# Shorter start-up and first-chunk handover: gate rounding moved to GpSimd, w_down scales turned through the token banks, and chunk 0's token rates computed inside chunk 1

A Trainium2 kernel in raw Bass, reviewed for correctness before it was run.

## The reference

~~~python
import numpy as np
import jax
import jax.numpy as jnp
def _softmax(x, axis=-1):
    return jax.nn.softmax(x, axis=axis)
def _gelu(x):
    return jax.nn.gelu(x, approximate=True)
def _silu(x):
    return jax.nn.silu(x)
def _sigmoid(x):
    return jax.nn.sigmoid(x)
def _layernorm(x, axis=-1, eps=1e-05):
    m = jnp.mean(x, axis=axis, keepdims=True)
    v = jnp.var(x, axis=axis, keepdims=True)
    return (x - m) / jnp.sqrt(v + eps)
def _scatter_add(tgt, idx, src, axis=0):
    return tgt.at[idx].add(src)
def _segment_sum(src, seg, n):
    return jax.ops.segment_sum(src, seg, n)
kernel_name = 'mk_adaln_ffn_d1_seqx_r8_f404a4'
def setup_inputs(seed: int=0):
    np.random.seed(seed)
    _w = jnp.asarray
    def _rec_inputs():
        import jax
        import jax.numpy as jnp
        _rk = jax.random.key(seed)
        x = -0.000125 + 0.9999 * jax.random.normal(jax.random.fold_in(_rk, 1), (128, 32, 512), jnp.float32)
        _lenS = 32 - jax.random.randint(jax.random.fold_in(_rk, 7), (128,), 0, max(1, 32 // 4) + 1, jnp.int32)
        _lenS2 = 32 - jax.random.randint(jax.random.fold_in(_rk, 8), (128,), 0, max(1, 32 // 4) + 1, jnp.int32)
        cond_128 = 0.0061147 + 1.02565 * jax.random.normal(jax.random.fold_in(_rk, 11), (128, 128), jnp.float32)
        fside_S_0 = -0.022604 + 0.987366 * jax.random.normal(jax.random.fold_in(_rk, 12), (32,), jnp.float32)
        return (x, cond_128, fside_S_0)
    x, cond_128, fside_S_0 = _rec_inputs()
    def _L0_cond_setup():
        import jax, jax.numpy as jnp
        import numpy as np
        from jax import lax
        N, C_IN, L = (32, 32, 512)
        C_OUT, K, GROUPS = (32, 9, 4)
        C_DIM, PAD, STRIDE = (128, 4, 1)
        key = jax.random.key(seed)
        k1, k2, k3, k4, k5 = jax.random.split(key, 5)
        x = jax.random.normal(k1, (N, C_IN, L), dtype=jnp.float32)
        c = jax.random.normal(k2, (N, C_DIM), dtype=jnp.float32)
        weight = jax.random.normal(k3, (C_OUT, C_IN // GROUPS, K), dtype=jnp.float32)
        c_weight = jax.random.normal(k4, (C_OUT, C_DIM), dtype=jnp.float32)
        bias = jax.random.normal(k5, (C_OUT,), dtype=jnp.float32)
        return {'x': x, 'c': c, 'weight': weight, 'c_weight': c_weight, 'bias': bias}
    _L0_cond_all = _L0_cond_setup()
    _L0_cond_in = {k: v for k, v in _L0_cond_all.items() if k in ('weight', 'c_weight')}
    del _L0_cond_all
    def _L0_ffn_setup():
        import jax, jax.numpy as jnp
        import numpy as np
        HIDDEN = 512
        INTER = 1376
        B, S = (2, 256)
        QMAX = 127.0
        def fake_quant(t, axis):
            s = jnp.max(jnp.abs(t), axis=axis, keepdims=True) / QMAX
            s = jnp.maximum(s, 1e-08)
            q = jnp.clip(jnp.round(t / s), -QMAX - 1.0, QMAX) * s
            return t + jax.lax.stop_gradient(q - t)
        def qlinear(x, w):
            xq = fake_quant(x, axis=-1)
            wq = fake_quant(w, axis=1)
            return jnp.einsum('bsh,oh->bso', xq, wq)
        key = jax.random.key(seed)
        k0, k1, k2, k3 = jax.random.split(key, 4)
        x = jax.random.normal(k0, (B, S, HIDDEN), dtype=jnp.float32)
        sc_h = 1.0 / np.sqrt(HIDDEN)
        sc_i = 1.0 / np.sqrt(INTER)
        w_gate = jax.random.normal(k1, (INTER, HIDDEN), dtype=jnp.float32) * sc_h
        w_up = jax.random.normal(k2, (INTER, HIDDEN), dtype=jnp.float32) * sc_h
        w_down = jax.random.normal(k3, (HIDDEN, INTER), dtype=jnp.float32) * sc_i
        return {'x': x, 'w_gate': w_gate, 'w_up': w_up, 'w_down': w_down}
    _L0_ffn_all = _L0_ffn_setup()
    _L0_ffn_in = {k: v for k, v in _L0_ffn_all.items() if k in ('w_gate', 'w_up', 'w_down')}
    del _L0_ffn_all
    return {'x': x, 'cond_128': cond_128, 'fside_S_0': fside_S_0, 'L0_cond_weight': _L0_cond_in['weight'], 'L0_cond_c_weight': _L0_cond_in['c_weight'], 'L0_ffn_w_gate': _L0_ffn_in['w_gate'], 'L0_ffn_w_up': _L0_ffn_in['w_up'], 'L0_ffn_w_down': _L0_ffn_in['w_down']}
def reference(x, cond_128, fside_S_0, L0_cond_weight, L0_cond_c_weight, L0_ffn_w_gate, L0_ffn_w_up, L0_ffn_w_down):
    import jax
    import jax.numpy as jnp
    def _L0_cond_ref(x, c, weight, c_weight, bias):
        import jax, jax.numpy as jnp
        import numpy as np
        from jax import lax
        N, C_IN, L = (32, 32, 512)
        C_OUT, K, GROUPS = (32, 9, 4)
        C_DIM, PAD, STRIDE = (128, 4, 1)
        out = lax.conv_general_dilated(x, weight, window_strides=(STRIDE,), padding=[(PAD, PAD)], dimension_numbers=('NCH', 'OIH', 'NCH'), feature_group_count=GROUPS)
        ctx = jnp.einsum('nd,od->no', c, c_weight)
        out = out + ctx[:, :, None] + bias[None, :, None]
        return out
    def _L0_ffn_ref(x, w_gate, w_up, w_down):
        import jax, jax.numpy as jnp
        import numpy as np
        HIDDEN = 512
        INTER = 1376
        B, S = (2, 256)
        QMAX = 127.0
        def fake_quant(t, axis):
            s = jnp.max(jnp.abs(t), axis=axis, keepdims=True) / QMAX
            s = jnp.maximum(s, 1e-08)
            q = jnp.clip(jnp.round(t / s), -QMAX - 1.0, QMAX) * s
            return t + jax.lax.stop_gradient(q - t)
        def qlinear(x, w):
            xq = fake_quant(x, axis=-1)
            wq = fake_quant(w, axis=1)
            return jnp.einsum('bsh,oh->bso', xq, wq)
        gate = qlinear(x, w_gate)
        up = qlinear(x, w_up)
        h = jax.nn.silu(gate) * up
        return qlinear(h, w_down)
    x = x + _L0_ffn_ref(_L0_cond_ref(x, cond_128, L0_cond_weight, L0_cond_c_weight, fside_S_0), L0_ffn_w_gate, L0_ffn_w_up, L0_ffn_w_down)
    return x
_drawn_inputs = setup_inputs
def setup_inputs(seed=0):
    import zlib
    import numpy as np
    out = dict(_drawn_inputs(seed))
    spreads = {}
    factors = {}
    for name, (base, spread) in spreads.items():
        noise = np.random.default_rng([zlib.crc32(name.encode()), seed]).standard_normal(out[name].shape)
        drawn = base * np.exp(spread * noise) if base else spread * noise
        out[name] = jnp.asarray(drawn.astype(out[name].dtype))
    for name, factor in factors.items():
        out[name] = (out[name] * factor).astype(out[name].dtype)
    return out
~~~

## The kernel before

This version passed the check below.

Parts that the change does not touch are left out, as marked.

~~~python
from contextlib import ExitStack
import concourse.bass as bass
from concourse import mybir
ALU = mybir.AluOpType
ACT = mybir.ActivationFunctionType
F32 = mybir.dt.float32
BF16 = mybir.dt.bfloat16
AX_X = mybir.AxisListType.X
P = 128
QMAX = 127.0
SMALLEST_SCALE = 1e-8
MAGIC = 12582912.0
PAD = 4
def adaln_ffn(nc, x, x_blocks, cond_t, bias, taps_wide, ctx_w_t, w_gate_up, w_down, out):
    N, C, L = x.shape
    BLOCK = 4 * PAD
    CI = P // BLOCK
    K = PAD * 2 + 1
    GROUPS = C // CI
    INTER = w_gate_up.shape[0]
    assert N == P and CI == 8 and L == 512
    KT = L // P
    JT = -(-INTER // P)
    TAIL = INTER - (JT - 1) * P
    REACH = BLOCK + 2 * PAD
    BLOCKS = x_blocks.shape[2]
    SPAN = 512 // CI
    SPANS = L // SPAN
    PER_SPAN = SPAN // BLOCK
    LEAST = 16
    LEFT = LEAST - 2 * PAD
    WIDTH = LEFT + REACH
    SLOTS = GROUPS * SPANS
    assert BLOCKS == L // BLOCK + 1 and taps_wide.shape == (CI, C * WIDTH + BLOCK - 1)
    CT = 4
    CHUNK = CT * P
    CHUNKS = C * N // CHUNK
    TPG = CI * P
    with ExitStack() as ctx:
        def sb(name, shape, dt=F32):
            return ctx.enter_context(nc.sbuf_tensor(name, shape, dt))
        def sem(name):
            return ctx.enter_context(nc.semaphore(name))
# ... lines 44 to 47 left out
        ACT_TILES = 7
        MAX_A, MAX_B, PLACES = 4, 8, JT + 2
        TOP, RATES = MAX_A, MAX_B
# ... lines 51 to 54 left out
        slab0 = sb("slab0", [P, BLOCKS * N])
        down_out = sb("down_out", [P, 2, L])
        xo_mem = sb("xo_mem", [P, CT * L])
        toeplitz = sb("toeplitz", [P, GROUPS, CI, WIDTH])
        ident = sb("ident", [P, P])
        ident_bf = sb("ident_bf", [P, P], BF16)
        cond_sb = sb("cond_sb", [P, N])
        ctx_w_sb = sb("ctx_w_sb", [P, C])
        bias_sb = sb("bias_sb", [P, C])
        shift = sb("shift", [P, C])
        gu_max = sb("gu_max", [P, JT, 2])
        gu_scale = sb("gu_scale", [P, JT, 2])
        gu_inv = sb("gu_inv", [P, JT, 2])
        d_max = sb("d_max", [P, KT])
# ... lines 69 to 91 left out
        yq = xo_mem[:, :].bitcast(BF16).rearrange("p (c l) -> p c l", c=CI)
        xo = xo_mem[:, :].rearrange("p (c l) -> p c l", c=CT)
        banks = [ctx.enter_context(nc.psum_tensor(f"bank{i}", [P, 512], F32)) for i in range(8)]
        conv_bank = banks[0:4]
        w_bank, xq_bank = banks[4:6], banks[6:8]
        gate_bank, up_bank, down_bank = banks[0:3], banks[3:6], banks[6:8]
        max_bank, rate_bank = gate_bank[2], up_bank[2]
        last_bank = [down_bank[0], down_bank[1], gate_bank[0], up_bank[0]]
        last_out = [down_out[:, 0, :], down_out[:, 1, :], sg[0], sg[1]]
        def halves(bank):
            return bank[:, :].bitcast(BF16)
        small_in = sem("small_in")
        taps_in = sem("taps_in")
# ... lines 105 to 118 left out
        yq_ready = sem("yq_ready")
        xq_turned = sem("xq_turned")
        xq_copied = sem("xq_copied")
        gu_max_ready = sem("gu_max_ready")
        gu_scale_ready = sem("gu_scale_ready")
        gu_inv_ready = sem("gu_inv_ready")
        w_rounded = sem("w_rounded")
        wq_ready = sem("wq_ready")
        w_turned = sem("w_turned")
        w_copied = sem("w_copied")
        d_max_ready = sem("d_max_ready")
        d_scale_ready = sem("d_scale_ready")
        d_inv_ready = sem("d_inv_ready")
# ... lines 132 to 159 left out
        GATE_UP_SLOTS = [0, 1, 2, 4, 5, 6, 8, 9, 10, 12, 13]
        DOWN_SLOTS = [18, 21, 24, 27]
        ROUND, CONVERT, TURN, COPY = 1, 2, 3, 4
        def weights_at(slots, q, lag):
            return slots.index(q - lag) if q - lag in slots else None
        ROUND_SLOTS = [[SPANS * (g + 1) + 3 * c // 4 for c in range(CI)] for g in range(GROUPS)]
        def channels_at(q, lag):
            return [(g, c) for g in range(GROUPS) for c in range(CI) if ROUND_SLOTS[g][c] + lag == q]
        XQ_USES = []
        for g in range(GROUPS):
            first = SPANS * (g + 1)
            XQ_USES += [(first + 2, "scales", g, 0), (first + 3, "scales", g, 1)]
            XQ_USES += [(first + at, "tokens", g, p) for p, at in enumerate((5, 6, 8, 9))]
        XQ_PER_GROUP = len(XQ_USES) // GROUPS
        def xq_uses_at(q, lag):
            return [n for n, use in enumerate(XQ_USES) if use[0] + lag == q]
        W_USES = JT + 2 * KT + 1
        LAST = CHUNKS - 1
        POOL_RATES = [j for j in range(JT) if j % 3 == 0 and j]
        DVE_RATES = [j for j in range(JT) if j not in POOL_RATES]
        ACT_CONVERTS, DVE_CONVERTS = list(range(0, JT, 2)), list(range(1, JT, 2))
        def rows(j):
            return P if j < JT - 1 else TAIL
        def place(j):
# ... lines 184 to 186 left out
        def _(sp):
            def load_slab(g, n):
# ... lines 189 to 191 left out
                blocks = slice(half, BLOCKS) if n else slice(0, half)
                sp.dma_start(slabs[g % 2][:, blocks, :], x_blocks[g, :, blocks, :]).then_inc(slab_in[g % 2][n], 16)
            def load_w(j):
                if j >= 4:
                    sp.wait_ge(wq_ready, j - 3)
                r = rows(j)
                sp.dma_start(w_in[0:r, j % 4, :, :], w_gate_up[P * j:P * j + r, :, :]).then_inc(w_tile_in[j % 4], 16)
            first = PER_SPAN * 2 + 1
            sp.dma_start(slabs[0][:, 0:first, :], x_blocks[0, :, 0:first, :]).then_inc(first_blocks_in, 16)
            load_w(0)
            sp.dma_start(slabs[0][:, first:BLOCKS // 2 + 1, :], x_blocks[0, :, first:BLOCKS // 2 + 1, :])\
# ... lines 203 to 230 left out
            def stored_then_load(c, t):
                sp.wait_ge(stored[t], 16 * (c + 1))
                load_residual(c + 1, t)
            sp.wait_ge(xq_turned, len(XQ_USES))
            for t in range(CT):
                load_residual(0, t)
# ... lines 237 to 251 left out
        def _(pool):
            pool.memset(ident[:, :], 0.0).then_inc(ident_step, 1)
            pool.memset(ident_bf[:, :], 0.0).then_inc(ident_step, 1)
            pool.wait_ge(ident_step, 2)
            for m in (ident, ident_bf):
                pool.affine_select(out=m[:, :], in_=m[:, :], compare_op=ALU.not_equal, fill=1.0, base=0,
                                   pattern=[[-1, P]], channel_multiplier=1).then_inc(ident_step, 1)
            def convert_gate_up(j):
                r = rows(j)
                pool.wait_ge(w_rounded, 2 * (j + 1))
                if j >= 2:
                    pool.wait_ge(w_turned, j - 1)
                pool.tensor_scalar(wq[0:r, j % 2, :, :], w_in[0:r, j % 4, :, :], -MAGIC, 1.0, ALU.add,
                                   ALU.mult).then_inc(wq_ready, 1)
            def convert_down(o):
                pool.wait_ge(d_rounded, o + 1)
                pool.wait_ge(w_turned, JT + 2 * o)
                pool.tensor_scalar(wdq, wd_in[:, o, :], -MAGIC, 1.0, ALU.add, ALU.mult).then_inc(wdq_ready, 1)
            def convert_y(g, c):
                n = CI * g + c
                pool.wait_ge(y_rounded, n + 1)
                if g:
                    pool.wait_ge(xq_turned, XQ_PER_GROUP * (g - 1) + 2 + c // 2 + 1)
                pool.tensor_scalar(yq[:, c, :], y[g % 2][:, c, :], -MAGIC, 1.0, ALU.add, ALU.mult)\
                    .then_inc(yq_ready, 1)
            for q in range(SLOTS + SPANS):
                for g, c in channels_at(q, 1):
                    convert_y(g, c)
                j = weights_at(GATE_UP_SLOTS, q, CONVERT)
                if j is not None:
                    convert_gate_up(j)
                o = weights_at(DOWN_SLOTS, q, CONVERT)
                if o is not None:
                    convert_down(o)
            def add_residual(c, t):
                pool.wait_ge(residual_in[t], 16 * (c + 1))
                pool.wait_ge(down_scaled, CT * c + t + 1)
                pool.tensor_tensor(xo[:, t, :], xo[:, t, :], down_out[:, t % 2, :], ALU.add).then_inc(out_ready, 1)
            def quantise(c, u):
                pool.wait_ge(rate_row_ready, c + 1)
                for j in range(JT):
                    r = rows(j)
                    hj = h[u][0:r, place(j), :]
                    pool.tensor_tensor(hj, hj, h[u][0:r, RATES, :], ALU.mult).then_inc(h_rated, 1)
                    if j == 1 and not (isinstance(c, int) and c < 1):
                        add_residual(c - 1, CT - 1)
                if not (isinstance(c, int) and c < 2):
                    pool.wait_ge(down_done, CT * (c - 1))
                for j in range(ACT_TILES, JT):
                    r = rows(j)
                    pool.wait_ge(h_rounded, JT * c + j + 1)
                    pool.sem_inc(rounded_seen, 1)
                    pool.tensor_scalar(hq[0:r, u, j, :], h[u][0:r, place(j), :], -MAGIC, 1.0, ALU.add,
                                       ALU.mult).then_inc(hq_last_ready, 1)
            def stage(c, u):
                for t in range(CT - 1):
# ... lines 308 to 315 left out
            for t in range(CT - 1):
                add_residual(LAST - 1, t)
            pool.wait_ge(rate_row_ready, LAST + 1)
            for n, j in enumerate(POOL_RATES):
                hj = h[1][:, place(j), :]
                pool.tensor_tensor(hj, hj, h[1][:, RATES, :], ALU.mult).then_inc(h_rated, 1)
                if n == 0:
                    add_residual(LAST - 1, CT - 1)
            for t in range(2):
                add_residual(LAST, t)
        @block.scalar
        def _(act):
            act.dma_start(toeplitz[:, :, :, :].rearrange("p g c o -> p (g c o)"),
                          bass.AP(taps_wide.tensor, 0, [[taps_wide.shape[1], CI], [1, BLOCK], [1, C * WIDTH]]))\
                .then_inc(taps_in, 16)
            act.dma_start(cond_sb[:, :], cond_t).then_inc(small_in, 16)
            act.dma_start(ctx_w_sb[:, :], ctx_w_t).then_inc(small_in, 16)
            act.dma_start(bias_sb[:, :], bias.partition_broadcast(P)).then_inc(small_in, 16)
            def round_gate_up(j):
                r = rows(j)
                act.wait_ge(gu_inv_ready, j + 1)
                for m in range(2):
                    wj = w_in[0:r, j % 4, m, :]
                    act.activation(wj, wj, ACT.Copy, bias=MAGIC, scale=gu_inv[0:r, j, m:m + 1]).then_inc(w_rounded, 1)
            def round_down(o):
                act.wait_ge(d_inv_ready, o + 1)
                act.activation(wd_in[:, o, :], wd_in[:, o, :], ACT.Copy, bias=MAGIC, scale=d_inv[:, o:o + 1])\
                    .then_inc(d_rounded, 1)
            def round_y(g, c):
                yc = y[g % 2][:, c, :]
# ... lines 346 to 348 left out
            def copy_gate_up(j):
                r = rows(j)
                act.wait_ge(w_turned, j + 1)
                src = halves(w_bank[j % 2]).rearrange("p (m k r) -> p m k r", m=2, k=KT)
                act.activation(wgu_t[:, :, :, P * j:P * j + r].rearrange("p m k r -> p (m k) r"),
                               src[:, :, :, 0:r].rearrange("p m k r -> p (m k) r"), ACT.Copy).then_inc(w_copied, 1)
            def copy_down(o):
                cols = slice(P * o, P * (o + 1))
                n = JT + 2 * o
                act.wait_ge(w_turned, n + 1)
                act.activation(wd_t[:, 0:8, cols],
                               halves(w_bank[n % 2]).rearrange("p (j r) -> p j r", j=8), ACT.Copy).then_inc(w_copied, 1)
                act.wait_ge(w_turned, n + 2)
                rest = halves(w_bank[(n + 1) % 2]).rearrange("p (j r) -> p j r", j=8)
                act.activation(wd_t[:, 8:JT - 1, cols], rest[:, 0:JT - 9, :], ACT.Copy)
                act.activation(wd_t[0:TAIL, JT - 1, cols], rest[0:TAIL, JT - 9, :], ACT.Copy).then_inc(w_copied, 1)
            def copy_down_scales():
                act.wait_ge(w_turned, W_USES)
                act.activation(wd_scale_row[:, :], w_bank[(W_USES - 1) % 2][:, :], ACT.Copy).then_inc(w_copied, 1)
            def copy_xq(n):
                _, kind, g, p = XQ_USES[n]
                act.wait_ge(xq_turned, n + 1)
                bank = xq_bank[n % 2]
                if kind == "scales":
                    at = TPG * g + 512 * p
                    act.activation(x_scale_row[:, at:at + 512], bank[:, :], ACT.Copy).then_inc(xq_copied, 1)
                else:
                    at = TPG * g + 2 * P * p
                    act.activation(xq_t[:, :, at:at + 2 * P], halves(bank).rearrange("p (k t) -> p k t", k=KT),
                                   ACT.Copy).then_inc(xq_copied, 1)
            for q in range(SLOTS):
                for n in xq_uses_at(q, 1):
                    copy_xq(n)
# ... lines 382 to 385 left out
                if o is not None:
                    copy_down(o)
                for g, c in channels_at(q, 0):
                    round_y(g, c)
                j = weights_at(GATE_UP_SLOTS, q, ROUND)
                if j is not None:
                    round_gate_up(j)
                o = weights_at(DOWN_SLOTS, q, ROUND)
                if o is not None:
                    round_down(o)
            copy_down_scales()
            def silu(c, u, j):
                r = rows(j)
                s = sg[j % 3][0:r, :]
                act.wait_ge(gate_scaled, JT * c + j + 1)
                act.activation(s, s, ACT.Silu, scale=gu_scale[0:r, j, 0:1]).then_inc(silu_done, 1)
            def round_h(c, u, j):
                r = rows(j)
                hj = h[u][0:r, place(j), :]
                act.wait_ge(h_rated, JT * c + j + 1)
                act.activation(hj, hj, ACT.Copy, bias=MAGIC).then_inc(h_rounded, 1)
            def convert_h(c, u, j):
                r = rows(j)
                if j == 0 and not (isinstance(c, int) and c < 2):
                    act.wait_ge(down_done, CT * (c - 1))
                act.wait_ge(h_rounded, JT * c + j + 1)
                act.activation(hq[0:r, u, j, :], h[u][0:r, place(j), :], ACT.Copy, bias=-MAGIC).then_inc(hq_ready, 1)
            def copy_rates(c, u):
                act.wait_ge(rate_turned, c + 1)
                act.activation(h[u][:, RATES, :], rate_bank[:, :], ACT.Copy).then_inc(rate_row_ready, 1)
            def stage(c, u):
                last = 0
                for j in range(JT):
                    silu(c, u, j)
                    upto = min(j + 1 + max(0, (j - 2) // 2), JT)
                    for i in range(last, upto):
                        round_h(c - 1, 1 - u, i)
                        if 0 < i <= ACT_TILES:
                            convert_h(c - 1, 1 - u, i - 1)
                    last = upto
                copy_rates(c, u)
            for j in range(JT):
                silu(0, 0, j)
                for n in xq_uses_at(SLOTS + j, 1):
                    copy_xq(n)
                for g, c in channels_at(SLOTS + j, 0):
                    round_y(g, c)
            copy_rates(0, 0)
            stage(1, 1)
            with act.Fori(0, (CHUNKS - 2) // 2) as k:
                stage(2 * k + 2, 0)
                stage(2 * k + 3, 1)
            def convert_last(n, j):
                r = rows(j)
                if n == 0:
                    act.wait_ge(down_done, CT * (LAST - 1))
                act.wait_ge(h_rounded, JT * LAST + j + 1)
                act.activation(hq[0:r, 1, j, :], h[1][0:r, place(j), :], ACT.Copy, bias=-MAGIC).then_inc(hq_ready, 1)
            for j in range(JT):
                r = rows(j)
# ... lines 446 to 449 left out
                hj = h[1][0:r, place(j), :]
                act.activation(hj, hj, ACT.Copy, bias=MAGIC).then_inc(h_rounded, 1)
                if j in ACT_CONVERTS:
                    convert_last(ACT_CONVERTS.index(j), j)
        @block.vector
        def _(dve):
            def scale_of(top, scale, top_ready, scale_ready, n):
                dve.wait_ge(top_ready, n)
                dve.tensor_scalar(scale, top, 1.0 / QMAX, SMALLEST_SCALE, ALU.mult, ALU.max).then_inc(scale_ready, 1)
            def inverse_of(scale, inv, scale_ready, inv_ready, n):
                dve.wait_ge(scale_ready, n)
                dve.reciprocal(inv, scale).then_inc(inv_ready, 1)
            def weights(q, step):
                if q in GATE_UP_SLOTS:
# ... lines 464 to 473 left out
                elif q in DOWN_SLOTS:
                    o = DOWN_SLOTS.index(q)
                    if step == 0:
                        dve.wait_ge(wd_tile_in[o], 16)
                        dve.tensor_reduce(d_max[:, o:o + 1], wd_in[:, o, :], AX_X, ALU.max,
                                          apply_absolute_value=True).then_inc(d_max_ready, 1)
                    elif step == 1:
                        scale_of(d_max[:, o:o + 1], d_scale[:, o:o + 1], d_max_ready, d_scale_ready, o + 1)
                    else:
                        inverse_of(d_scale[:, o:o + 1], d_inv[:, o:o + 1], d_scale_ready, d_inv_ready, o + 1)
            def add_shift(q):
                g, i = divmod(q, SPANS)
                if i == 0 and g >= 2:
                    dve.wait_ge(yq_ready, CI * (g - 1))
                dve.wait_ge(conv_done, q + 1)
                dve.tensor_tensor(y[g % 2][:, :, SPAN * i:SPAN * (i + 1)],
                                  conv_bank[q % 4][:, :].rearrange("p (c l) -> p c l", c=CI),
                                  shift[:, CI * g:CI * (g + 1)].unsqueeze(2).broadcast_to([P, CI, SPAN]),
                                  ALU.add).then_inc(y_ready, 1)
            def fold_y(q):
                g, i = divmod(q, SPANS)
                dve.wait_ge(y_ready, q + 1)
                dve.tensor_reduce(y_part[:, g % 2, :, i // 2:i // 2 + 1], y[g % 2][:, :, SPAN * (i - 1):SPAN * (i + 1)],
                                  AX_X, ALU.max, apply_absolute_value=True).then_inc(y_part_ready, 1)
                if i == SPANS - 1:
                    cols = slice(CI * g, CI * (g + 1))
                    dve.wait_ge(y_part_ready, SPANS // 2 * (g + 1))
                    dve.tensor_reduce(y_max[:, g % 2, :], y_part[:, g % 2, :, :], AX_X, ALU.max).then_inc(y_max_ready, 1)
                    scale_of(y_max[:, g % 2, :], x_scale[:, cols], y_max_ready, x_scale_ready, g + 1)
                    inverse_of(x_scale[:, cols], x_inv[:, cols], x_scale_ready, x_inv_ready, g + 1)
            for q in range(SLOTS):
                if q == 0:
                    weights(q, 0)
                    dve.wait_ge(small_in, 48)
                    dve.wait_ge(ctx_done, 1)
                    dve.tensor_tensor(shift[:, :], xq_bank[0][:, 0:C], bias_sb[:, :], ALU.add).then_inc(shift_ready, 1)
                    weights(q, 1)
                    dve.wait_ge(shift_ready, 1)
                    weights(q, 2)
                    add_shift(q)
# ... lines 514 to 520 left out
            def scale_gate(c, u, j):
                r = rows(j)
                if not (isinstance(c, int) and c == 0 and j < 3):
                    dve.wait_ge(h_ready, JT * c + j - (2 if j > 2 else 1))
                dve.wait_ge(gate_done, JT * c + j + 1)
                dve.tensor_tensor(sg[j % 3][0:r, :], gate_bank[j % 3][0:r, :],
                                  x_scale_row[0:r, bass.ds(c * CHUNK, CHUNK)], ALU.mult).then_inc(gate_scaled, 1)
            def multiply_up(c, u, j):
                r = rows(j)
                dve.wait_ge(up_done, JT * c + j + 1)
                dve.wait_ge(silu_done, JT * c + j + 1)
                dve.scalar_tensor_tensor(h[u][0:r, place(j), :], up_bank[j % 3][0:r, :], gu_scale[0:r, j, 1:2],
                                         sg[j % 3][0:r, :], ALU.mult, ALU.mult).then_inc(h_ready, 1)
            def fold_max(c, u, n, j, first, last, to):
                dve.wait_ge(h_ready, JT * c + j + 1)
                if n:
                    dve.wait_ge(max_part, 3 * c + n)
                dve.tensor_reduce(h[u][:, to, :], h[u][:, first:last + 1, :].rearrange("p j t -> p t j"), AX_X,
                                  ALU.max, apply_absolute_value=True).then_inc(max_part, 1)
            def gate_up_stage(c, u):
                scale_gate(c, u, 0)
                for j in range(1, JT):
                    scale_gate(c, u, j)
                    if j == 1 and not (isinstance(c, int) and c < 2):
                        dve.wait_ge(hq_ready, ACT_TILES * (c - 1))
                        dve.wait_ge(hq_last_ready, (JT - ACT_TILES) * (c - 1))
                    multiply_up(c, u, j - 1)
                    if j == 5:
                        fold_max(c, u, 0, 3, 0, MAX_A - 1, MAX_A)
                    if j == 8:
                        fold_max(c, u, 1, 6, MAX_A, MAX_B - 1, MAX_B)
            def last_fold(c, u):
                fold_max(c, u, 2, JT - 1, MAX_B, PLACES - 1, TOP)
            def token_rates(c, u):
                token_scale = x_scale[:, bass.ds(CT * c, CT)]
                dve.wait_ge(max_turned, c + 1)
                dve.tensor_reduce(h_max[:, u, :], max_bank[:, :].rearrange("p (t s) -> p t s", t=CT), AX_X,
                                  ALU.max).then_inc(h_max_ready, 1)
                dve.wait_ge(h_max_ready, c + 1)
                dve.tensor_tensor(h_top[:, u, :], h_max[:, u, :], token_scale, ALU.mult).then_inc(h_step, 1)
                dve.wait_ge(h_step, 3 * c + 1)
                dve.tensor_scalar(h_scale[:, u, :], h_top[:, u, :], 1.0 / QMAX, SMALLEST_SCALE, ALU.mult,
                                  ALU.max).then_inc(h_step, 1)
                dve.wait_ge(h_step, 3 * c + 2)
                dve.reciprocal(h_inv[:, u, :], h_scale[:, u, :]).then_inc(h_step, 1)
                dve.wait_ge(h_step, 3 * c + 3)
                dve.tensor_tensor(h_rate[:, u, :], h_inv[:, u, :], token_scale, ALU.mult).then_inc(rate_ready, 1)
            def scale_down(c, u, t):
                if not (isinstance(c, int) and c == 0 and t < 2):
                    dve.wait_ge(out_ready, CT * c + t - 1)
                dve.wait_ge(down_done, CT * c + t + 1)
                dve.scalar_tensor_tensor(down_out[:, t % 2, :], down_bank[t % 2][:, :], h_scale[:, u, t:t + 1],
                                         wd_scale_row[:, :], ALU.mult, ALU.mult).then_inc(down_scaled, 1)
            def stage(c, u):
                gate_up_stage(c, u)
# ... lines 576 to 580 left out
                for t in range(2, CT):
                    scale_down(c - 1, 1 - u, t)
            dve.wait_ge(yq_ready, CI * (GROUPS - 1))
            dve.wait_ge(w_turned, W_USES)
            for b in range(2):
                dve.memset(h[b][TAIL:P, PLACES - 1, :], 0.0).then_inc(tail_zero, 1)
            dve.wait_ge(tail_zero, 2)
            gate_up_stage(0, 0)
            multiply_up(0, 0, JT - 1)
            last_fold(0, 0)
            token_rates(0, 0)
            dve.wait_ge(yq_ready, CI * GROUPS)
            stage(1, 1)
            with dve.Fori(0, (CHUNKS - 2) // 2) as k:
                stage(2 * k + 2, 0)
                stage(2 * k + 3, 1)
            dve.wait_ge(rate_row_ready, CHUNKS)
            dve.wait_ge(down_done, CT * (LAST - 1))
            def convert_last(n, j):
                r = rows(j)
                dve.wait_ge(h_rounded, JT * LAST + j + 1)
                dve.tensor_scalar(hq[0:r, 1, j, :], h[1][0:r, place(j), :], -MAGIC, 1.0, ALU.add,
                                  ALU.mult).then_inc(hq_ready_dve, 1)
            converted = 0
            for n, j in enumerate(DVE_RATES):
                r = rows(j)
                hj = h[1][0:r, place(j), :]
                dve.tensor_tensor(hj, hj, h[1][0:r, RATES, :], ALU.mult).then_inc(h_rated_dve, 1)
                if converted < len(DVE_CONVERTS) and DVE_CONVERTS[converted] <= j - 3:
                    convert_last(converted, DVE_CONVERTS[converted])
# ... lines 611 to 613 left out
            for t in range(CT):
# ... lines 615 to 617 left out
                dve.scalar_tensor_tensor(last_out[t], last_bank[t][:, :], h_scale[:, 1, t:t + 1],
                                         wd_scale_row[:, :], ALU.mult, ALU.mult).then_inc(down_scaled, 1)
            for t in range(2, CT):
                dve.wait_ge(down_scaled, CT * LAST + t + 1)
# ... lines 622 to 624 left out
        def _(pe):
            def conv_span(q):
# ... lines 627 to 636 left out
                for b in range(PER_SPAN + 1):
# ... lines 638 to 641 left out
                    last = pe.matmul(out_span[:, :, lo:hi], slabs[g % 2][:, PER_SPAN * i + b, :],
                                     toeplitz[:, g, :, tap:tap + hi - lo],
                                     start=(b == 0), stop=(b == PER_SPAN), skip_group_check=True)
                last.then_inc(conv_done, 1)
            def turn_gate_up(j):
                r = rows(j)
                pe.wait_ge(wq_ready, j + 1)
                if j >= 2:
                    pe.wait_ge(w_copied, j - 1)
                dst = halves(w_bank[j % 2]).rearrange("p (m k r) -> p m k r", m=2, k=KT)
                for m in range(2):
                    for k in range(KT):
                        last = pe.transpose(dst[:, m, k, 0:r], wq[0:r, j % 2, m, P * k:P * (k + 1)],
                                            ident_bf[0:r, 0:r])
                last.then_inc(w_turned, 1)
            def turn_down(o):
                pe.wait_ge(wdq_ready, o + 1)
                for half, js in enumerate((range(0, 8), range(8, JT))):
                    n = JT + 2 * o + half
                    pe.wait_ge(w_copied, n - 1)
                    dst = halves(w_bank[n % 2]).rearrange("p (j r) -> p j r", j=8)
                    for j in js:
                        r = rows(j)
                        last = pe.transpose(dst[0:r, j - js[0], :], wdq[:, P * j:P * j + r], ident_bf[:, :])
                    last.then_inc(w_turned, 1)
            def spread(bank, column, n):
                for t in range(n):
                    last = pe.transpose(bank[:, P * t:P * (t + 1)], column(t).broadcast_to([P, P]), ident[:, :])
                return last
            def turn_down_scales():
                pe.wait_ge(w_copied, W_USES - 2)
                pe.wait_ge(d_scale_ready, KT)
                spread(w_bank[(W_USES - 1) % 2], lambda t: d_scale[:, t:t + 1], KT).then_inc(w_turned, 1)
            def turn_xq(n):
                _, kind, g, p = XQ_USES[n]
                if n >= 2:
                    pe.wait_ge(xq_copied, n - 1)
                bank = xq_bank[n % 2]
                if kind == "scales":
                    pe.wait_ge(x_scale_ready, g + 1)
                    first = CI * g + 4 * p
                    spread(bank, lambda t: x_scale[:, first + t:first + t + 1], 4).then_inc(xq_turned, 1)
                else:
                    pe.wait_ge(yq_ready, CI * g + 2 * p + 2)
                    dst = halves(bank).rearrange("p (k c n) -> p k c n", k=KT, c=2)
                    for k in range(KT):
                        for c in range(2):
                            last = pe.transpose(dst[:, k, c, :], yq[:, 2 * p + c, P * k:P * (k + 1)], ident_bf[:, :])
                    last.then_inc(xq_turned, 1)
            pe.wait_ge(taps_in, 16)
            for q in range(SLOTS):
                conv_span(q)
                if q == 0:
                    pe.wait_ge(small_in, 48)
                    pe.matmul(xq_bank[0][:, 0:C], cond_sb[:, :], ctx_w_sb[:, :], start=True, stop=True)\
                        .then_inc(ctx_done, 1)
                    pe.wait_ge(ident_step, 4)
                if q == SPANS:
                    pe.wait_ge(shift_ready, 1)
                j = weights_at(GATE_UP_SLOTS, q, TURN)
                if j is not None:
                    turn_gate_up(j)
                o = weights_at(DOWN_SLOTS, q, TURN)
                if o is not None:
                    turn_down(o)
                for n in xq_uses_at(q, 0):
                    turn_xq(n)
            turn_down_scales()
            def gate_up(c, u):
                for j in range(JT):
                    r = rows(j)
                    for m, (bank, done, free) in enumerate(((gate_bank, gate_done, gate_scaled),
                                                            (up_bank, up_done, h_ready))):
                        if not (isinstance(c, int) and c == 0 and j < 3):
                            pe.wait_ge(free, JT * c + j - (2 if j > 2 else 1))
                        if j == 2 and not (isinstance(c, int) and c == 0):
                            pe.wait_ge(rate_row_ready if m else h_max_ready, c)
                        for k in range(KT):
                            last = pe.matmul(bank[j % 3][0:r, :], wgu_t[:, m, k, P * j:P * j + r],
                                             xq_t[:, k, bass.ds(c * CHUNK, CHUNK)], start=(k == 0), stop=(k == KT - 1))
                        last.then_inc(done, 1)
                    if isinstance(c, int) and c == 0:
                        for n in xq_uses_at(SLOTS + j, 0):
                            turn_xq(n)
            def turn_max(c, u):
                pe.wait_ge(max_part, 3 * (c + 1))
                for t in range(CT):
                    last = pe.transpose(max_bank[:, P * t:P * (t + 1)], h[u][:, TOP, P * t:P * (t + 1)], ident[:, :])
                last.then_inc(max_turned, 1)
            def spread_rates(c, u):
                pe.wait_ge(rate_ready, c + 1)
                spread(rate_bank, lambda t: h_rate[:, u, t:t + 1], CT).then_inc(rate_turned, 1)
            def down(c, u, t):
                if not (isinstance(c, int) and c == 0 and t < 2):
                    pe.wait_ge(down_scaled, CT * c + t - 1)
                for j in range(JT):
                    r = rows(j)
                    if t == 0:
# ... lines 740 to 743 left out
                    last = pe.matmul(down_bank[t % 2][:, :], hq[0:r, u, j, P * t:P * (t + 1)], wd_t[0:r, j, :],
                                     start=(j == 0), stop=(j == JT - 1))
                last.then_inc(down_done, 1)
            def stage(c, u):
                gate_up(c, u)
                down(c - 1, 1 - u, 0)
                down(c - 1, 1 - u, 1)
                down(c - 1, 1 - u, 2)
                turn_max(c, u)
                down(c - 1, 1 - u, 3)
                spread_rates(c, u)
            pe.wait_ge(y_ready, SLOTS)
            pe.wait_ge(w_copied, W_USES)
            pe.wait_ge(xq_copied, XQ_PER_GROUP)
            gate_up(0, 0)
            pe.wait_ge(xq_copied, len(XQ_USES))
            turn_max(0, 0)
            spread_rates(0, 0)
            stage(1, 1)
            with pe.Fori(0, (CHUNKS - 2) // 2) as k:
                stage(2 * k + 2, 0)
                stage(2 * k + 3, 1)
            pe.wait_ge(down_scaled, CT * LAST)
            pe.wait_ge(gate_scaled, JT * CHUNKS)
# ... lines 768 to 779 left out
def kernel(x, cond_128, fside_S_0, L0_cond_weight, L0_cond_c_weight, L0_ffn_w_gate, L0_ffn_w_up, L0_ffn_w_down):
# ... lines 781 to 793 left out
    spaced[:, :, 2 * PAD:2 * PAD + taps.shape[2]] = taps
    taps_wide = np.zeros((ci, c * 2 * step + step - 1), taps.dtype)
    taps_wide[:, step - 1:] = spaced.reshape(ci, -1)
    arrays = {
        "x": np.ascontiguousarray(x),
        "x_blocks": x_blocks,
        "cond_t": np.ascontiguousarray(np.asarray(cond_128).T),
        "bias": np.ascontiguousarray(fside_S_0),
        "taps_wide": taps_wide,
        "ctx_w_t": np.ascontiguousarray(np.asarray(L0_cond_c_weight).T),
        "w_gate_up": np.stack((np.asarray(L0_ffn_w_gate), np.asarray(L0_ffn_w_up)), axis=1),
        "w_down": np.ascontiguousarray(L0_ffn_w_down),
    }
    nc = bacc.Bacc("TRN2", target_bir_lowering=False, num_devices=1)
    args = [nc.dram_tensor(n, a.shape, mybir.dt.from_np(a.dtype), kind="ExternalInput").ap() for n, a in arrays.items()]
    out = nc.dram_tensor("out", arrays["x"].shape, F32, kind="ExternalOutput").ap()
# ... lines 810 to 813 left out
~~~

## The change

The change shortens the path from the convolution phase into the pipelined FFN. GpSimd now rounds the gate half of each weight tile while ScalarE rounds the up half. The row of w_down scales is turned through the token-transpose banks instead of a last use of the weight banks, and the two small context operands arrive in one DMA. Chunk 0's gate/up matmuls start as soon as the first bank is free, and its maxima and rates go through the still idle down banks in the middle of chunk 1's gate/up stage, so TensorE need not stop between the two chunks.

~~~diff
--- before.py
+++ after.py
@@ -10,9 +10,9 @@
 QMAX = 127.0
 SMALLEST_SCALE = 1e-8
 MAGIC = 12582912.0
 PAD = 4
-def adaln_ffn(nc, x, x_blocks, cond_t, bias, taps_wide, ctx_w_t, w_gate_up, w_down, out):
+def adaln_ffn(nc, x, x_blocks, cond_ctx, bias, taps_wide, w_gate_up, w_down, out):
     N, C, L = x.shape
     BLOCK = 4 * PAD
     CI = P // BLOCK
     K = PAD * 2 + 1
@@ -57,10 +57,9 @@
         xo_mem = sb("xo_mem", [P, CT * L])
         toeplitz = sb("toeplitz", [P, GROUPS, CI, WIDTH])
         ident = sb("ident", [P, P])
         ident_bf = sb("ident_bf", [P, P], BF16)
-        cond_sb = sb("cond_sb", [P, N])
-        ctx_w_sb = sb("ctx_w_sb", [P, C])
+        cond_ctx_sb = sb("cond_ctx_sb", [P, N + C])
         bias_sb = sb("bias_sb", [P, C])
         shift = sb("shift", [P, C])
         gu_max = sb("gu_max", [P, JT, 2])
         gu_scale = sb("gu_scale", [P, JT, 2])
@@ -94,9 +93,12 @@
         banks = [ctx.enter_context(nc.psum_tensor(f"bank{i}", [P, 512], F32)) for i in range(8)]
         conv_bank = banks[0:4]
         w_bank, xq_bank = banks[4:6], banks[6:8]
         gate_bank, up_bank, down_bank = banks[0:3], banks[3:6], banks[6:8]
-        max_bank, rate_bank = gate_bank[2], up_bank[2]
+        def max_bank_of(c):
+            return down_bank[0] if isinstance(c, int) and c == 0 else gate_bank[2]
+        def rate_bank_of(c):
+            return down_bank[1] if isinstance(c, int) and c == 0 else up_bank[2]
         last_bank = [down_bank[0], down_bank[1], gate_bank[0], up_bank[0]]
         last_out = [down_out[:, 0, :], down_out[:, 1, :], sg[0], sg[1]]
         def halves(bank):
             return bank[:, :].bitcast(BF16)
@@ -121,9 +123,10 @@
         xq_copied = sem("xq_copied")
         gu_max_ready = sem("gu_max_ready")
         gu_scale_ready = sem("gu_scale_ready")
         gu_inv_ready = sem("gu_inv_ready")
-        w_rounded = sem("w_rounded")
+        gate_rounded = sem("gate_rounded")
+        up_rounded = sem("up_rounded")
         wq_ready = sem("wq_ready")
         w_turned = sem("w_turned")
         w_copied = sem("w_copied")
         d_max_ready = sem("d_max_ready")
@@ -167,14 +170,17 @@
             return [(g, c) for g in range(GROUPS) for c in range(CI) if ROUND_SLOTS[g][c] + lag == q]
         XQ_USES = []
         for g in range(GROUPS):
             first = SPANS * (g + 1)
+            if g == GROUPS - 1:
+                XQ_USES += [(first + 4, "scales of w_down", g, 0)]
             XQ_USES += [(first + 2, "scales", g, 0), (first + 3, "scales", g, 1)]
             XQ_USES += [(first + at, "tokens", g, p) for p, at in enumerate((5, 6, 8, 9))]
-        XQ_PER_GROUP = len(XQ_USES) // GROUPS
+        XQ_USES.sort(key=lambda use: use[0])
+        XQ_PER_GROUP = 2 + CI // 2
         def xq_uses_at(q, lag):
             return [n for n, use in enumerate(XQ_USES) if use[0] + lag == q]
-        W_USES = JT + 2 * KT + 1
+        W_USES = JT + 2 * KT
         LAST = CHUNKS - 1
         POOL_RATES = [j for j in range(JT) if j % 3 == 0 and j]
         DVE_RATES = [j for j in range(JT) if j not in POOL_RATES]
         ACT_CONVERTS, DVE_CONVERTS = list(range(0, JT, 2)), list(range(1, JT, 2))
@@ -255,11 +261,17 @@
             pool.wait_ge(ident_step, 2)
             for m in (ident, ident_bf):
                 pool.affine_select(out=m[:, :], in_=m[:, :], compare_op=ALU.not_equal, fill=1.0, base=0,
                                    pattern=[[-1, P]], channel_multiplier=1).then_inc(ident_step, 1)
+            def round_gate(j):
+                r = rows(j)
+                pool.wait_ge(gu_inv_ready, j + 1)
+                wj = w_in[0:r, j % 4, 0, :]
+                pool.tensor_scalar(wj, wj, gu_inv[0:r, j, 0:1], MAGIC, ALU.mult, ALU.add).then_inc(gate_rounded, 1)
             def convert_gate_up(j):
                 r = rows(j)
-                pool.wait_ge(w_rounded, 2 * (j + 1))
+                pool.wait_ge(gate_rounded, j + 1)
+                pool.wait_ge(up_rounded, j + 1)
                 if j >= 2:
                     pool.wait_ge(w_turned, j - 1)
                 pool.tensor_scalar(wq[0:r, j % 2, :, :], w_in[0:r, j % 4, :, :], -MAGIC, 1.0, ALU.add,
                                    ALU.mult).then_inc(wq_ready, 1)
@@ -279,8 +291,11 @@
                     convert_y(g, c)
                 j = weights_at(GATE_UP_SLOTS, q, CONVERT)
                 if j is not None:
                     convert_gate_up(j)
+                j = weights_at(GATE_UP_SLOTS, q, ROUND)
+                if j is not None:
+                    round_gate(j)
                 o = weights_at(DOWN_SLOTS, q, CONVERT)
                 if o is not None:
                     convert_down(o)
             def add_residual(c, t):
@@ -327,17 +342,15 @@
         def _(act):
             act.dma_start(toeplitz[:, :, :, :].rearrange("p g c o -> p (g c o)"),
                           bass.AP(taps_wide.tensor, 0, [[taps_wide.shape[1], CI], [1, BLOCK], [1, C * WIDTH]]))\
                 .then_inc(taps_in, 16)
-            act.dma_start(cond_sb[:, :], cond_t).then_inc(small_in, 16)
-            act.dma_start(ctx_w_sb[:, :], ctx_w_t).then_inc(small_in, 16)
+            act.dma_start(cond_ctx_sb[:, :], cond_ctx).then_inc(small_in, 16)
             act.dma_start(bias_sb[:, :], bias.partition_broadcast(P)).then_inc(small_in, 16)
-            def round_gate_up(j):
+            def round_up(j):
                 r = rows(j)
                 act.wait_ge(gu_inv_ready, j + 1)
-                for m in range(2):
-                    wj = w_in[0:r, j % 4, m, :]
-                    act.activation(wj, wj, ACT.Copy, bias=MAGIC, scale=gu_inv[0:r, j, m:m + 1]).then_inc(w_rounded, 1)
+                wj = w_in[0:r, j % 4, 1, :]
+                act.activation(wj, wj, ACT.Copy, bias=MAGIC, scale=gu_inv[0:r, j, 1:2]).then_inc(up_rounded, 1)
             def round_down(o):
                 act.wait_ge(d_inv_ready, o + 1)
                 act.activation(wd_in[:, o, :], wd_in[:, o, :], ACT.Copy, bias=MAGIC, scale=d_inv[:, o:o + 1])\
                     .then_inc(d_rounded, 1)
@@ -361,18 +374,17 @@
                 act.wait_ge(w_turned, n + 2)
                 rest = halves(w_bank[(n + 1) % 2]).rearrange("p (j r) -> p j r", j=8)
                 act.activation(wd_t[:, 8:JT - 1, cols], rest[:, 0:JT - 9, :], ACT.Copy)
                 act.activation(wd_t[0:TAIL, JT - 1, cols], rest[0:TAIL, JT - 9, :], ACT.Copy).then_inc(w_copied, 1)
-            def copy_down_scales():
-                act.wait_ge(w_turned, W_USES)
-                act.activation(wd_scale_row[:, :], w_bank[(W_USES - 1) % 2][:, :], ACT.Copy).then_inc(w_copied, 1)
             def copy_xq(n):
                 _, kind, g, p = XQ_USES[n]
                 act.wait_ge(xq_turned, n + 1)
                 bank = xq_bank[n % 2]
                 if kind == "scales":
                     at = TPG * g + 512 * p
                     act.activation(x_scale_row[:, at:at + 512], bank[:, :], ACT.Copy).then_inc(xq_copied, 1)
+                elif kind == "scales of w_down":
+                    act.activation(wd_scale_row[:, :], bank[:, :], ACT.Copy).then_inc(xq_copied, 1)
                 else:
                     at = TPG * g + 2 * P * p
                     act.activation(xq_t[:, :, at:at + 2 * P], halves(bank).rearrange("p (k t) -> p k t", k=KT),
                                    ACT.Copy).then_inc(xq_copied, 1)
@@ -388,13 +400,12 @@
                 for g, c in channels_at(q, 0):
                     round_y(g, c)
                 j = weights_at(GATE_UP_SLOTS, q, ROUND)
                 if j is not None:
-                    round_gate_up(j)
+                    round_up(j)
                 o = weights_at(DOWN_SLOTS, q, ROUND)
                 if o is not None:
                     round_down(o)
-            copy_down_scales()
             def silu(c, u, j):
                 r = rows(j)
                 s = sg[j % 3][0:r, :]
                 act.wait_ge(gate_scaled, JT * c + j + 1)
@@ -411,14 +422,19 @@
                 act.wait_ge(h_rounded, JT * c + j + 1)
                 act.activation(hq[0:r, u, j, :], h[u][0:r, place(j), :], ACT.Copy, bias=-MAGIC).then_inc(hq_ready, 1)
             def copy_rates(c, u):
                 act.wait_ge(rate_turned, c + 1)
-                act.activation(h[u][:, RATES, :], rate_bank[:, :], ACT.Copy).then_inc(rate_row_ready, 1)
+                act.activation(h[u][:, RATES, :], rate_bank_of(c)[:, :], ACT.Copy).then_inc(rate_row_ready, 1)
             def stage(c, u):
                 last = 0
                 for j in range(JT):
                     silu(c, u, j)
-                    upto = min(j + 1 + max(0, (j - 2) // 2), JT)
+                    if isinstance(c, int) and c == 1:
+                        if j == 4:
+                            copy_rates(0, 0)
+                        upto = (0, 0, 0, 0, 0, 1, 2, 3, 5, 6, JT)[j]
+                    else:
+                        upto = min(j + 1 + max(0, (j - 2) // 2), JT)
                     for i in range(last, upto):
                         round_h(c - 1, 1 - u, i)
                         if 0 < i <= ACT_TILES:
                             convert_h(c - 1, 1 - u, i - 1)
@@ -429,9 +445,8 @@
                 for n in xq_uses_at(SLOTS + j, 1):
                     copy_xq(n)
                 for g, c in channels_at(SLOTS + j, 0):
                     round_y(g, c)
-            copy_rates(0, 0)
             stage(1, 1)
             with act.Fori(0, (CHUNKS - 2) // 2) as k:
                 stage(2 * k + 2, 0)
                 stage(2 * k + 3, 1)
@@ -503,9 +518,9 @@
                     inverse_of(x_scale[:, cols], x_inv[:, cols], x_scale_ready, x_inv_ready, g + 1)
             for q in range(SLOTS):
                 if q == 0:
                     weights(q, 0)
-                    dve.wait_ge(small_in, 48)
+                    dve.wait_ge(small_in, 32)
                     dve.wait_ge(ctx_done, 1)
                     dve.tensor_tensor(shift[:, :], xq_bank[0][:, 0:C], bias_sb[:, :], ALU.add).then_inc(shift_ready, 1)
                     weights(q, 1)
                     dve.wait_ge(shift_ready, 1)
@@ -544,8 +559,10 @@
                     if j == 1 and not (isinstance(c, int) and c < 2):
                         dve.wait_ge(hq_ready, ACT_TILES * (c - 1))
                         dve.wait_ge(hq_last_ready, (JT - ACT_TILES) * (c - 1))
                     multiply_up(c, u, j - 1)
+                    if j == 3 and isinstance(c, int) and c == 1:
+                        token_rates(0, 0)
                     if j == 5:
                         fold_max(c, u, 0, 3, 0, MAX_A - 1, MAX_A)
                     if j == 8:
                         fold_max(c, u, 1, 6, MAX_A, MAX_B - 1, MAX_B)
@@ -553,9 +570,9 @@
                 fold_max(c, u, 2, JT - 1, MAX_B, PLACES - 1, TOP)
             def token_rates(c, u):
                 token_scale = x_scale[:, bass.ds(CT * c, CT)]
                 dve.wait_ge(max_turned, c + 1)
-                dve.tensor_reduce(h_max[:, u, :], max_bank[:, :].rearrange("p (t s) -> p t s", t=CT), AX_X,
+                dve.tensor_reduce(h_max[:, u, :], max_bank_of(c)[:, :].rearrange("p (t s) -> p t s", t=CT), AX_X,
                                   ALU.max).then_inc(h_max_ready, 1)
                 dve.wait_ge(h_max_ready, c + 1)
                 dve.tensor_tensor(h_top[:, u, :], h_max[:, u, :], token_scale, ALU.mult).then_inc(h_step, 1)
                 dve.wait_ge(h_step, 3 * c + 1)
@@ -587,9 +604,8 @@
             dve.wait_ge(tail_zero, 2)
             gate_up_stage(0, 0)
             multiply_up(0, 0, JT - 1)
             last_fold(0, 0)
-            token_rates(0, 0)
             dve.wait_ge(yq_ready, CI * GROUPS)
             stage(1, 1)
             with dve.Fori(0, (CHUNKS - 2) // 2) as k:
                 stage(2 * k + 2, 0)
@@ -667,12 +683,8 @@
             def spread(bank, column, n):
                 for t in range(n):
                     last = pe.transpose(bank[:, P * t:P * (t + 1)], column(t).broadcast_to([P, P]), ident[:, :])
                 return last
-            def turn_down_scales():
-                pe.wait_ge(w_copied, W_USES - 2)
-                pe.wait_ge(d_scale_ready, KT)
-                spread(w_bank[(W_USES - 1) % 2], lambda t: d_scale[:, t:t + 1], KT).then_inc(w_turned, 1)
             def turn_xq(n):
                 _, kind, g, p = XQ_USES[n]
                 if n >= 2:
                     pe.wait_ge(xq_copied, n - 1)
@@ -680,8 +692,11 @@
                 if kind == "scales":
                     pe.wait_ge(x_scale_ready, g + 1)
                     first = CI * g + 4 * p
                     spread(bank, lambda t: x_scale[:, first + t:first + t + 1], 4).then_inc(xq_turned, 1)
+                elif kind == "scales of w_down":
+                    pe.wait_ge(d_scale_ready, KT)
+                    spread(bank, lambda t: d_scale[:, t:t + 1], KT).then_inc(xq_turned, 1)
                 else:
                     pe.wait_ge(yq_ready, CI * g + 2 * p + 2)
                     dst = halves(bank).rearrange("p (k c n) -> p k c n", k=KT, c=2)
                     for k in range(KT):
@@ -690,11 +705,11 @@
                     last.then_inc(xq_turned, 1)
             pe.wait_ge(taps_in, 16)
             for q in range(SLOTS):
                 conv_span(q)
-                if q == 0:
-                    pe.wait_ge(small_in, 48)
-                    pe.matmul(xq_bank[0][:, 0:C], cond_sb[:, :], ctx_w_sb[:, :], start=True, stop=True)\
+                if q == 1:
+                    pe.wait_ge(small_in, 32)
+                    pe.matmul(xq_bank[0][:, 0:C], cond_ctx_sb[:, 0:N], cond_ctx_sb[:, N:N + C], start=True, stop=True)\
                         .then_inc(ctx_done, 1)
                     pe.wait_ge(ident_step, 4)
                 if q == SPANS:
                     pe.wait_ge(shift_ready, 1)
@@ -705,33 +720,43 @@
                 if o is not None:
                     turn_down(o)
                 for n in xq_uses_at(q, 0):
                     turn_xq(n)
-            turn_down_scales()
             def gate_up(c, u):
                 for j in range(JT):
                     r = rows(j)
                     for m, (bank, done, free) in enumerate(((gate_bank, gate_done, gate_scaled),
                                                             (up_bank, up_done, h_ready))):
                         if not (isinstance(c, int) and c == 0 and j < 3):
                             pe.wait_ge(free, JT * c + j - (2 if j > 2 else 1))
-                        if j == 2 and not (isinstance(c, int) and c == 0):
+                        if j == 2 and not (isinstance(c, int) and c < 2):
                             pe.wait_ge(rate_row_ready if m else h_max_ready, c)
+                        if isinstance(c, int) and c == 0 and m and j < 2:
+                            if j == 0:
+                                pe.wait_ge(y_ready, SLOTS)
+                            else:
+                                pe.wait_ge(w_copied, W_USES)
                         for k in range(KT):
                             last = pe.matmul(bank[j % 3][0:r, :], wgu_t[:, m, k, P * j:P * j + r],
                                              xq_t[:, k, bass.ds(c * CHUNK, CHUNK)], start=(k == 0), stop=(k == KT - 1))
                         last.then_inc(done, 1)
                     if isinstance(c, int) and c == 0:
                         for n in xq_uses_at(SLOTS + j, 0):
                             turn_xq(n)
+                    if isinstance(c, int) and c == 1:
+                        if j == 2:
+                            pe.wait_ge(xq_copied, len(XQ_USES))
+                            turn_max(0, 0)
+                        if j == 4:
+                            spread_rates(0, 0)
             def turn_max(c, u):
                 pe.wait_ge(max_part, 3 * (c + 1))
                 for t in range(CT):
-                    last = pe.transpose(max_bank[:, P * t:P * (t + 1)], h[u][:, TOP, P * t:P * (t + 1)], ident[:, :])
+                    last = pe.transpose(max_bank_of(c)[:, P * t:P * (t + 1)], h[u][:, TOP, P * t:P * (t + 1)], ident[:, :])
                 last.then_inc(max_turned, 1)
             def spread_rates(c, u):
                 pe.wait_ge(rate_ready, c + 1)
-                spread(rate_bank, lambda t: h_rate[:, u, t:t + 1], CT).then_inc(rate_turned, 1)
+                spread(rate_bank_of(c), lambda t: h_rate[:, u, t:t + 1], CT).then_inc(rate_turned, 1)
             def down(c, u, t):
                 if not (isinstance(c, int) and c == 0 and t < 2):
                     pe.wait_ge(down_scaled, CT * c + t - 1)
                 for j in range(JT):
@@ -751,15 +776,12 @@
                 down(c - 1, 1 - u, 2)
                 turn_max(c, u)
                 down(c - 1, 1 - u, 3)
                 spread_rates(c, u)
-            pe.wait_ge(y_ready, SLOTS)
-            pe.wait_ge(w_copied, W_USES)
+            pe.wait_ge(w_copied, JT)
             pe.wait_ge(xq_copied, XQ_PER_GROUP)
+            pe.wait_ge(y_ready, SLOTS - 3)
             gate_up(0, 0)
-            pe.wait_ge(xq_copied, len(XQ_USES))
-            turn_max(0, 0)
-            spread_rates(0, 0)
             stage(1, 1)
             with pe.Fori(0, (CHUNKS - 2) // 2) as k:
                 stage(2 * k + 2, 0)
                 stage(2 * k + 3, 1)
@@ -796,12 +818,11 @@
     taps_wide[:, step - 1:] = spaced.reshape(ci, -1)
     arrays = {
         "x": np.ascontiguousarray(x),
         "x_blocks": x_blocks,
-        "cond_t": np.ascontiguousarray(np.asarray(cond_128).T),
+        "cond_ctx": np.concatenate((np.asarray(cond_128).T, np.asarray(L0_cond_c_weight).T), axis=1),
         "bias": np.ascontiguousarray(fside_S_0),
         "taps_wide": taps_wide,
-        "ctx_w_t": np.ascontiguousarray(np.asarray(L0_cond_c_weight).T),
         "w_gate_up": np.stack((np.asarray(L0_ffn_w_gate), np.asarray(L0_ffn_w_up)), axis=1),
         "w_down": np.ascontiguousarray(L0_ffn_w_down),
     }
     nc = bacc.Bacc("TRN2", target_bir_lowering=False, num_devices=1)
~~~

## The check

The check is the build for the chip, then a run in the instruction-level simulator with its race detector on. The run must end, and the outputs must be finite and agree with the reference within bounds. The ways it can end:

A. it passes
B. a data race: two accesses to the same memory (SBUF, PSUM or DRAM) that nothing orders, a PSUM bank conflict among them
C. a semaphore race: a wait that different increments can meet, or an increment or clear that is not ordered with a wait and can change what the wait sees
D. deadlock or hang: instructions wait on each other for ever, whether the build finds the cycle, the simulator stops, or the run times out
E. NaN or inf turns up in an output or on the way
F. wrong values: finite, but they differ from the reference by more than the check allows
G. a read of memory that was never written or still holds another tile's data, or an access out of bounds
H. the build refuses the kernel: no space, an operand or instruction that the hardware rules do not allow, or a check of the builder such as low-precision accumulation
I. the chip stops the program with an error

## The review, before the run

Constants: JT=11, KT=4, SLOTS=32, SPANS=8, CHUNKS=8, ACT_TILES=7.

**Relaxed start of chunk 0.** Conv spans 28 to 31 sit in banks 0 to 3.
- `pe.wait_ge(y_ready, SLOTS - 3)` is 29, so `add_shift(28)` has read bank 0, the target of gate j=0.
- Up j=0 takes bank 3, after the wait for `SLOTS`. Gate j=1 and j=2 take banks 1 and 2 after that same wait.
- Up j=1 and j=2 take banks 4 and 5, after `pe.wait_ge(w_copied, W_USES)`.
- `W_USES` is 19, which matches 11 + 8 increments of both `w_turned` and `w_copied`. The first 11 copies are all gate/up, so `w_copied >= JT` covers `wgu_t`.

**DVE's wait before writing `h`.** `w_turned >= 19` can now be met at q=30, before `conv_span(31)`. DVE has already waited for `conv_done` 32 in `add_shift(31)`, so any overlay of `h` on slab memory stays covered. Weight-buffer readers are finished at 19.

**Token banks.** After the sort there are 25 uses in distinct slots, with the w_down scales at n=20 (slot 36).
- Group 2 and earlier keep their indices, so the `convert_y` waits (at most 18) still name the right transposes.
- `turn_xq(n)` waits for `xq_copied >= n-1`. For n=20 to 24 the needed copies are made by ACT at j=3, 4, 5, 6 and 7, before PE needs them at j=4, 5, 6, 8 and 9.
- SP waits for `len(XQ_USES)`, 25, which PE reaches.
- `wd_scale_row` reaches DVE through `xq_copied` 25, PE, then `down_done`.

**Chunk 0's maxima in bank 6, rates in bank 7.**
- PE waits for `xq_copied` 25 before `turn_max(0, 0)`, so both banks have been read out.
- DVE reads bank 6 in `token_rates`, and PE waits for `rate_ready` before going on to `down(0, 0, 0)`.
- ACT reads bank 7 in `copy_rates(0, 0)`. The `hq` data that `down` waits for depends on `rate_row_ready`, then `h_rated`, then ACT's rounding, so `down(0, 0, 1)` is ordered too.
- Dropping the j=2 wait for c=1 is sound, because banks 2 and 5 no longer hold chunk 0's maxima or rates. The `gate_scaled`/`h_ready` >= 12 waits cover their last tiles.
- For c=2 the counts are `h_max_ready` 2 and `rate_row_ready` 2. Symbolic c and c=1 choose `gate_bank[2]` and `up_bank[2]` on all three engines.

**Deadlock over that handover.**
- PE runs j=0..2, `turn_max`, j=3, j=4, `spread_rates`. `turn_max` needs `max_part` 3, produced before DVE's stage 1.
- DVE calls `token_rates` after `scale_gate(3)` and `multiply_up(2)`, giving `gate_scaled` 15 and `h_ready` 14. PE's j=4 needs only 13 of each.
- ACT issues `silu(1,1,4)` before `copy_rates(0, 0)`, so DVE's `multiply_up(4)` is fed.
- The tuple `(0, 0, 0, 0, 0, 1, 2, 3, 5, 6, JT)` gives 11 roundings and 7 conversions. `rate_row_ready` ends at 8.

**Gate rounding on Pool.** The halves of `w_in` are disjoint. Separate semaphores `gate_rounded` and `up_rounded` each have one producer. Every round comes one slot before its convert. `load_w` still waits for `wq_ready`, which follows both roundings. Pool now blocks on `gu_inv_ready` one slot earlier. The latest case is round 10 at q=14, which needs DVE slot 13, while DVE first needs `yq_ready` at slot 16. There is no cycle.

**Context.** Two DMAs give 32, and both waiters use 32. Moving the matmul to q=1 is safe: span 1 lies in the first 9 blocks, and no conv bank is reused before q=4. Bank 6 is next written at slot 10, after `shift_ready`. Argument order matches the dictionary.

**Numerics.** The multiply may round before MAGIC is added, where ScalarE used one fused step. Only near-exact ties can change.

**Least trusted.** `np.concatenate` of two transposed arrays returns a column-major array, and `np.ascontiguousarray` is gone. That matters only if the hidden runner copies raw memory; an indexed assignment is unaffected. Next is any hidden line still naming `w_rounded` or `max_bank`.

A 87%, B 4%, C 1%, D 3%, E 0.5%, F 2%, G 0.5%, H 1.5%, I 0.5%

Forecast: A

## The result

The version passed the check.

## Why

The run ended, the race detector reported nothing, and the values agreed. The lines below account for that. The slips named are not run.

**Entry to chunk 0.** `pe.wait_ge(y_ready, SLOTS - 3)` asks for 29, so `add_shift(28)` has read bank 0 before gate j=0 writes it. Up j=0 takes bank 3, which held span 31, and waits for `SLOTS` first. Up j=1 takes bank 4, a weight bank, and waits for `w_copied` 19. With 28 in place of 29, gate j=0 could write bank 0 while VectorE still reads span 28.

**Token banks.** The w_down use has slot 36. `XQ_USES.sort(key=lambda use: use[0])` makes it n=20, after every index that `convert_y` names. Its bank is free because `turn_xq(20)` waits for `xq_copied` 19.

Without the sort it would be n=18, and the scales at slots 34 and 35 would be 19 and 20. At j=3 TensorE would stand in `turn_xq(20)`, waiting for a nineteenth copy. ScalarE would stand in `copy_xq(19)`, waiting for a twentieth turn. Neither could move.

**Chunk 0's maxima and rates.** They go to banks 6 and 7, behind `pe.wait_ge(xq_copied, len(XQ_USES))`, that is 25. Bank 6 is read by `token_rates(0, 0)`, and TensorE waits for `rate_ready` before any `down`. Bank 7 is read by `copy_rates(0, 0)`. Its `rate_row_ready` starts the rating, which leads through `h_rated` and `h_rounded` to the `hq` tiles that `down` multiplies.

The j=2 wait can be dropped for c=1 because of this move. Had the maxima stayed in `gate_bank[2]`, `turn_max(0, 0)`, which now follows j=2 of chunk 1, could write over that gate product before VectorE reads it.

**Order of the handover.**
- TensorE runs chunk 1 j=0 to 2, `turn_max`, j=3, j=4, `spread_rates`.
- VectorE reaches `token_rates(0, 0)` after `multiply_up` of j=2. It has then raised `gate_scaled` to 15 and `h_ready` to 14, and TensorE's j=4 needs 13 of each.
- ScalarE reaches `copy_rates(0, 0)` after `silu(1, 1, 4)`, so every silu that VectorE needs before `token_rates` is already behind it.

Had `copy_rates(0, 0)` stayed in front of `stage(1, 1)`, ScalarE would wait there for `rate_turned`, with `silu(1, 1, 0)` behind it. VectorE would wait in `multiply_up` j=0 for that silu. TensorE would wait at up j=2 for `h_ready` 12, ahead of its `spread_rates`. The three would wait for ever.

**Gate rounding.** GpSimd and ScalarE write different halves of `w_in`, and `convert_gate_up` waits on both `gate_rounded` and `up_rounded`. One shared count of `2 * (j + 1)` would let ScalarE's next rounding stand in for a missing gate half.

**Context operands.** There are two small DMAs, and both waits ask for 32. A wait left at 48 would never end.

**Not settled.** Lines left out hold part of `conv_span` and of `down`, so their waits are known only through the pass. The run gives no error figure, so the effect of rounding the gate half on GpSimd is not measured. The run's time is not shown either.

## On a chip

The GpSimd reference page says the ordinary elementwise path computes in fp32, but nothing shown says how GpSimd rounds between the multiply by `gu_inv` and the add of `MAGIC` on a chip, so near-ties may land differently there. The PSUM page says two engines in one bank and quadrant at once raise an error on the chip; the semaphore orders above keep them apart in the banks named there, but no run on a chip is shown.

## The review in hindsight

The forecast was right. The deciding step was walking the handover engine by engine with counts: "giving `gate_scaled` 15 and `h_ready` 14. PE's j=4 needs only 13 of each." Together with the bank walk for chunk 0's maxima and rates, it covered two places where moving work into chunk 1 could have made a cycle or a bank conflict.

One reason given there is not the binding one. The review says ScalarE issues `silu(1,1,4)` before `copy_rates(0, 0)`, "so DVE's `multiply_up(4)` is fed". `multiply_up` of j=4 comes after `token_rates` and cannot close the cycle. The condition that matters is that `silu(1, 1, 2)` and earlier stand in front of `copy_rates`, because `token_rates` follows `multiply_up` of j=2. The printed order satisfies both.

The column-major doubt about `np.concatenate` was left open, with the note that it matters only for a raw copy; the pass shows that it did no harm in this run.

## What to carry to other kernels

When a step moves from between two stages into the middle of the later one, write each engine's new order side by side and compare the counts raised before each wait with the counts it asks for. When a new user joins a rotating set of banks, check that its index follows issue order, since waits and bank parity go by index. When a wait is dropped, name the bank it protected and show that nothing in that bank is still needed. When one engine's job is split over two, give each its own semaphore.
